# A change to a kernel

A Trainium2 kernel in Tile for eight cores. Each change is traced through the code before it is run; then its result is given, and at the end why.

## The inputs

From the reference program:

~~~python
kernel_name = 'mk_xattn_ffn_d1_seqx_r8_fab4b9'
~~~

The reference program's inputs, by name, type and shape, before any split over the cores:

~~~text
x: bfloat16 [32, 64, 512]
ctx_4096: bfloat16 [32, 64, 512]
L0_ffn_gate_w: bfloat16 [16, 512]
L0_ffn_w_gate_up: bfloat16 [16, 256, 512]
L0_ffn_w_down: bfloat16 [16, 512, 128]
L0_ffn_shared_w_gate_up: bfloat16 [1024, 512]
L0_ffn_shared_w_down: bfloat16 [512, 512]
~~~

## The kernel

This version passes the check below.

~~~python
import ml_dtypes
import numpy as np
from concourse import mybir
from concourse.libnrt import PhysicalAddress, get_dma_mask_from_physical, logical_to_physical_core_id
F32 = mybir.dt.float32
F32R = mybir.dt.float32r
BF = mybir.dt.bfloat16
ACT = mybir.ActivationFunctionType
ALU = mybir.AluOpType
AX = mybir.AxisListType
def input_shard_spec():
    return {
        "x": (("core_a", "core_b", "hbm"), None, None),
        "ctx_4096": (("core_a", "core_b", "hbm"), None, None),
    }
def _round_r(a):
    u = np.ascontiguousarray(a, np.float32).view(np.uint32).astype(np.uint64)
    u = (u + 0x7FF + ((u >> 12) & 1)) & 0xFFFFF000
    return u.astype(np.uint32).view(np.float32)
def _dft(n):
    t = np.arange(n)
    re = [np.cos(2 * np.pi * f * t / n) for f in range(n // 2 + 1)]
    im = [-np.sin(2 * np.pi * f * t / n) for f in range(n // 2 + 1)]
    fwd = np.array(re + im[1 : n // 2])
    swp = np.array(im + re[1 : n // 2])
    s = np.full(n // 2 + 1, 2.0)
    s[0] = s[-1] = 1.0
    c = np.array([s[f] * re[f] / n for f in range(n // 2 + 1)])
    sn = np.array([-s[f] * im[f] / n for f in range(n // 2 + 1)])
    m1 = np.concatenate([c, c[1 : n // 2]])
    m2 = np.concatenate([sn, -sn[1 : n // 2]])
    return fwd, swp, m1, m2
def _consts():
    fwd, swp, m1, m2 = _dft(64)
    two = lambda a: np.kron(np.eye(2), a)
    fq, fs = two(fwd.T), two(swp.T)
    i1, i2 = two(m1), two(m2)
    fw, sw, n1, n2 = _dft(128)
    wf = np.concatenate([fw.T[:64], fw.T[:64]])
    ext = np.zeros((64, 128))
    ext[np.arange(64), np.arange(64)] = 1
    ext[63, 64:] = 1
    vb, vc = ext @ fw.T, ext @ sw.T
    vb, vc = np.concatenate([vb, vb]), np.concatenate([vc, vc])
    z = np.zeros((128, 64))
    g1 = np.concatenate([z, n1[:, :64], z], 1)
    g2 = np.concatenate([z, -n2[:, :64], z], 1)
    first = np.concatenate([fq, fs, i1, i2], 1)
    rest = np.concatenate([vb, vc, wf, g1, g2, np.eye(128)], 1)
    return _round_r(first), _round_r(rest)
class Bank:
    def __init__(self):
        self.users, self.slot, self.busy = 0, None, {}
class Step:
    def __init__(self, eng, dur, fn, deps, banks, prio):
        self.eng, self.dur, self.fn, self.deps, self.banks, self.prio = eng, dur, fn, deps, banks, prio
        self.end = None
class Plan:
    def __init__(self, nbanks):
        self.steps, self.made, self.free = [], {}, [0.0] * nbanks
    def at(self, key, t):
        s = Step("DMA", 0, None, [], [], 0)
        s.end = t
        self.made.setdefault(key, []).append(s)
    def add(self, eng, dur, prio, fn, r="", w="", banks=()):
        deps = [s for k in r.split() for s in self.made[k]]
        s = Step(eng, dur, fn, deps, list(banks), prio)
        s.slack = 2 * prio if prio < 100 else 500 if eng == "PE" else 200 if prio < 300 else 350
        if eng == "PE" and 400 <= prio < 1000:
            s.prio, s.slack = prio - 440, 300
        for b in s.banks:
            b.users += 1
        for k in w.split():
            self.made.setdefault(k, []).append(s)
        self.steps.append(s)
    def order(self, t0):
        free = dict.fromkeys(("PE", "ACT", "DVE", "POOL", "WIRE"), t0)
        todo, out = list(self.steps), []
        while todo:
            best = None
            for s in todo:
                if any(d.end is None for d in s.deps):
                    continue
                t = free[s.eng]
                for d in s.deps:
                    lag = (0 if s.eng == "PE" else 50) if d.eng == s.eng else 215 if d.eng == "PE" else (
                        260 if s.eng == "PE" else 140)
                    if s.eng == "PE" and 60 <= s.prio < 100 and t > 24000:
                        lag += 300
                    t = max(t, d.end + lag)
                for b in s.banks:
                    for e, d in b.busy.items():
                        if e != s.eng:
                            t = max(t, d + (220 if e == "PE" else 110))
                need = sum(b.slot is None for b in s.banks)
                if need:
                    m = sorted(self.free)[need - 1]
                    if m == float("inf"):
                        continue
                    t = max(t, m)
                k = (t + s.slack, s.prio)
                if best is None or k < best[0]:
                    best = (k, s)
            s = best[1]
            t = best[0][0] - s.slack
            for b in s.banks:
                if b.slot is None:
                    b.slot = min(range(len(self.free)), key=lambda i: self.free[i])
                    self.free[b.slot] = float("inf")
                b.users -= 1
            s.end = free[s.eng] = t + s.dur * (1.6 if s.eng == "PE" and t < 13600 else 1)
            for b in s.banks:
                b.busy[s.eng] = s.end
                if b.users == 0:
                    self.free[b.slot] = s.end + 110
            todo.remove(s)
            out.append((t, s))
        return out
def kernel(tc, ins, outs):
    nc = tc.nc
    out = outs[0]
    x, ctx = ins["x"], ins["ctx_4096"]
    c1, c2 = _consts()
    c1d = nc.inline_tensor(c1, name="dft_first")
    c2d = nc.inline_tensor(c2, name="dft_rest")
    sel = np.zeros((16, 16, 128), ml_dtypes.bfloat16)
    sel[np.arange(16), np.arange(16)] = 1.0
    seld = nc.inline_tensor(sel.reshape(16, 2048), name="expert_sel")
    with tc.sbuf_pool(name="const", bufs=1) as cp, tc.sbuf_pool(name="work", bufs=1) as wp, \
            tc.psum_pool(name="psum", bufs=1) as pp:
        xt = cp.tile([128, 2, 512], BF, name="xt")
        ct = cp.tile([128, 2, 512], BF, name="ct")
        k1 = cp.tile([128, 512], F32R, name="k1")
        k2 = cp.tile([128, 128 * 3 + 192 * 2 + 128], F32R, name="k2")
        xv = x.rearrange("(p b) s d -> (b s) p d", p=2)
        cv = ctx.rearrange("(p b) s d -> (b s) p d", p=2)
        selt = cp.tile([16, 16, 128], BF, name="selt")
        fz = cp.tile([128, 256], BF, name="fz")
        nc.vector.memset(fz[:], 0.0)
        warm = cp.tile([128, 1], F32, name="warm")
        with tc.manual_schedule(engines={mybir.EngineType.Activation, mybir.EngineType.SP}):
            nc.sync.dma_start(out=xt[:, 0], in_=xv[:, 0])
            nc.scalar.dma_start(out=ct[:, 0], in_=cv[:, 0])
            nc.sync.dma_start(out=k1[:, 0:256].bitcast(F32), in_=c1d[:, 0:256])
            nc.scalar.activation(warm[:], fz[:, 0:1], ACT.Exp)
            nc.scalar.dma_start(out=k1[:, 256:512].bitcast(F32), in_=c1d[:, 256:512])
            nc.scalar.dma_start(out=ct[:, 1], in_=cv[:, 1])
            nc.sync.dma_start(out=xt[:, 1], in_=xv[:, 1])
            nc.sync.dma_start(out=k2[:].bitcast(F32), in_=c2d[:, :])
            nc.scalar.dma_start(out=selt[:], in_=seld[:, :].rearrange("e (f p) -> e f p", f=16))
        fq, fs, i1, i2 = (k1[:, j * 128 : (j + 1) * 128] for j in range(4))
        vb, vc, wf = (k2[:, j * 128 : (j + 1) * 128] for j in range(3))
        g1, g2 = k2[:, 384:576], k2[:, 576:768]
        identr = k2[:, 768:896]
        gwt_b = cp.tile([128, 4, 16], BF, name="gwt_b")
        wg = cp.tile([128, 4, 4096], BF, name="wg")
        wd = cp.tile([128, 1, 8192], BF, name="wd")
        sg = cp.tile([128, 4, 1024], BF, name="sg")
        sd = cp.tile([128, 4, 512], BF, name="sd")
        gu, dn = ins["L0_ffn_w_gate_up"], ins["L0_ffn_w_down"]
        nc.sync.dma_start_transpose(gwt_b[:], ins["L0_ffn_gate_w"][:, :])
        nc.sync.dma_start_transpose(sg[:], ins["L0_ffn_shared_w_gate_up"][:, :])
        nc.sync.dma_start_transpose(sd[:], ins["L0_ffn_shared_w_down"][:, :])
        for j in range(4):
            nc.sync.dma_start_transpose(
                wg[:, :, j * 1024 : (j + 1) * 1024], gu[4 * j : 4 * j + 4].rearrange("e i h -> (e i) h"))
            nc.sync.dma_start_transpose(
                wd[:, :, j * 2048 : (j + 1) * 2048], dn[4 * j : 4 * j + 4].rearrange("e h i -> (e h) i"))
        cts = nc.dram_tensor("combine_rows", [16, 128], BF)
        plan = Plan(6)
        for key, t in (("x0", 11050), ("c0", 11650), ("k1", 11900), ("k1b", 12300), ("c1", 12950), ("x1", 13300), ("k2", 14400),
                       ("selt", 15000), ("gwb", 15500), ("sg", 17700), ("sd", 19800), ("wg0", 23600), ("wd0", 25400),
                       ("wg1", 29200), ("wd1", 31200), ("wg2", 35200), ("wd2", 37200), ("wg3", 41200), ("wd3", 43200)):
            plan.at(key, t)
        bank = [pp.tile([128, 512], F32, name=f"bank{i}") for i in range(6)]
        x1 = [pp.tile([128, 512], F32, name=f"x1_{p}") for p in range(2)]
        add = plan.add
        V, A, G, T = nc.vector, nc.scalar, nc.gpsimd, nc.tensor
        vec = lambda n, fast=False: 70 + n * (0.53 if fast else 1.04)
        act = lambda n: 70 + n * 0.84
        mmr = lambda n: 45 + n * 0.52
        mhalf = cp.tile([128, 1], F32, name="mhalf")
        G.memset(mhalf[:], -0.5)
        identb = cp.tile([128, 128], BF, name="identb")
        gwt = cp.tile([128, 4, 16], F32R, name="gwt")
        add("POOL", 230, 60, lambda: G.tensor_copy(identb[:], identr.bitcast(F32)), "k2", "identb")
        add("POOL", 180, 200, lambda: G.tensor_copy(gwt[:], gwt_b[:]), "gwb", "gwt")
        def new(name, shape, dt=F32):
            return wp.tile(shape, dt, name=name)
        def stats(p, n, src, r, pr):
            st, mv, rs = new(f"st{p}{n}", [128, 6]), new(f"mv{p}{n}", [128, 2]), new(f"rs{p}{n}", [128, 1])
            add("DVE", 602, pr, lambda: V.bn_stats(st[:], src), r, f"st{p}{n}")
            add("DVE", 75, pr, lambda: V.bn_aggr(mv[:], st[:]), f"st{p}{n}", f"mv{p}{n}")
            add("DVE", 70, pr, lambda: V.tensor_scalar(out=rs[:], in0=mv[:, 1:2], scalar1=1e-5, scalar2=None, op0=ALU.add),
                f"mv{p}{n}", f"ve{p}{n}")
            add("POOL", 505, pr, lambda: G.tensor_tensor(out=rs[:], in0=rs[:], in1=mhalf[:], op=ALU.pow),
                f"ve{p}{n}", f"rs{p}{n}")
            return mv, rs
        def attend(p):
            pr = 10 if p == 0 else 500
            ctr = new(f"ctr{p}", [128, 512], F32R)
            if p == 0:
                add("ACT", 520, pr, lambda: A.copy(ctr[:], ct[:, p]), f"c{p}", f"ctr{p}")
            else:
                add("DVE", 330, pr, lambda: V.tensor_copy(ctr[:], ct[:, p]), f"c{p}", f"ctr{p}")
            mv, rs = stats(p, 0, xt[:, p], f"x{p}", pr)
            q, fr = new(f"q{p}", [128, 512], F32R), new(f"fr{p}", [128, 128], F32R)
            add("DVE", 400, pr, lambda: V.tensor_scalar(out=q[:], in0=xt[:, p], scalar1=mv[:, 0:1], scalar2=None,
                                                        op0=ALU.subtract), f"mv{p}0", f"q{p}")
            add("DVE", 200, pr, lambda: V.tensor_scalar(out=fr[:], in0=fq.bitcast(F32), scalar1=rs[:], scalar2=None,
                                                        op0=ALU.mult), f"rs{p}0 k1", f"fr{p}")
            pv = new(f"pv{p}", [128, 2, 2, 2, 256], F32R)
            kbc = pv[:, 1].rearrange("c a b n -> c a (b n)").bitcast(F32)
            prd = pv[:, 0].rearrange("c a b n -> c a (b n)")
            for h in range(2):
                sl = slice(256 * h, 256 * h + 256)
                kb, qb = Bank(), Bank()
                def keys(kb=kb, sl=sl):
                    for i, f in enumerate((fq, fs)):
                        T.matmul(bank[kb.slot][:, 256 * i : 256 * i + 256], f, ctr[:, sl], start=True, stop=True)
                add("PE", 2 * mmr(256), pr + 1, keys, f"ctr{p} k1", f"kp{p}{h}", [kb])
                add("PE", mmr(256), pr, lambda qb=qb, sl=sl: T.matmul(
                    bank[qb.slot][:, 0:256], fr[:], q[:, sl], start=True, stop=True), f"q{p} fr{p}", f"qa{p}{h}", [qb])
                add("ACT", act(512), pr, lambda h=h, kb=kb: A.copy(kbc[:, h], bank[kb.slot][:]), f"kp{p}{h}", f"kbc{p}{h}", [kb])
                add("DVE", 602, pr, lambda sl=sl, h=h, qb=qb: V.tensor_tensor(
                    out=prd[:, :, sl], in0=bank[qb.slot][:, 0:256].unsqueeze(1).to_broadcast([128, 2, 256]),
                    in1=kbc[:, h].rearrange("c (i n) -> c i n", i=2), op=ALU.mult),
                    f"qa{p}{h} kbc{p}{h}", f"pr{p}{h}", [qb])
            m8, d8, nm = new(f"m8{p}", [128, 8, 8]), new(f"d8{p}", [128, 8, 8]), new(f"nm{p}", [128, 8])
            ee, mk, z = new(f"ee{p}", [128, 8, 64]), new(f"mk{p}", [128, 8, 64]), new(f"z{p}", [128, 8])
            w, wt = new(f"w{p}", [128, 8, 64], F32R), new(f"wt{p}", [128, 512], F32R)
            vbc = new(f"vbc{p}", [128, 2, 2, 512])
            cb_ = [Bank(), Bank()]
            co = lambda h: bank[cb_[h].slot][:, 0:256].rearrange("c (g t) -> c g t", g=4)
            for h in range(2):
                for c in range(2):
                    def corr(h=h, c=c):
                        o, cb = bank[cb_[h].slot][:, 128 * c : 128 * c + 128], 2 * h + c
                        T.matmul(o, prd[:, 0, cb * 128 : cb * 128 + 128], i1, start=True, stop=False)
                        T.matmul(o, prd[:, 1, cb * 128 : cb * 128 + 128], i2, start=False, stop=True)
                    add("PE", 2 * mmr(128), pr, corr, f"pr{p}{h} k1b", f"co{p}{h}", [cb_[h]])
            for h in range(2):
                g4 = slice(4 * h, 4 * h + 4)
                def top(h=h):
                    for g in range(4):
                        V.max(out=m8[:, 4 * h + g], in_=co(h)[:, g])
                add("DVE", 524, pr, top, f"co{p}{h}", f"m8{p}{h}", [cb_[h]])
                add("DVE", 75, pr - 40, lambda g4=g4: V.tensor_scalar(
                    out=nm[:, g4], in0=m8[:, g4, 0], scalar1=-1.0, scalar2=None, op0=ALU.mult), f"m8{p}{h}", f"nm{p}{h}")
                for u in range(2):
                    def expo(h=h, u=u):
                        for g in (2 * u, 2 * u + 1):
                            A.activation(ee[:, 4 * h + g], co(h)[:, g], ACT.Exp, bias=nm[:, 4 * h + g : 4 * h + g + 1])
                    add("ACT", 397, pr + h, expo, f"nm{p}{h} co{p}{h}", f"ee{p}{h}", [cb_[h]])
            add("DVE", 135, pr - 40, lambda: V.tensor_tensor(
                out=d8[:], in0=m8[:], in1=nm[:].unsqueeze(2).to_broadcast([128, 8, 8]), op=ALU.add), f"nm{p}0 nm{p}1", f"d8{p}")
            add("ACT", 150, pr - 40, lambda: A.activation(d8[:], d8[:], ACT.Exp), f"d8{p}", f"e8{p}")
            def norm():
                V.reduce_sum(z[:], d8[:], axis=AX.X)
                V.reciprocal(z[:], z[:])
            add("DVE", 270, pr + 1, norm, f"e8{p}", f"z{p}")
            for h in range(2):
                g4 = slice(4 * h, 4 * h + 4)
                add("DVE", 335, pr + 3 - 3 * h, lambda g4=g4, h=h: V.tensor_tensor(
                    out=mk[:, g4], in0=co(h), in1=m8[:, g4, 7:8].to_broadcast([128, 4, 64]), op=ALU.is_ge),
                    f"m8{p}{h}", f"mk{p}{h}", [cb_[h]])
                far = p == 1 or h == 0
                add("POOL" if far else "DVE", 570 if far else 335, pr + 2, lambda g4=g4, e=G if far else V: e.tensor_tensor(
                    out=mk[:, g4], in0=mk[:, g4], in1=z[:, g4].unsqueeze(2).to_broadcast([128, 4, 64]), op=ALU.mult),
                    f"z{p} mk{p}{h}", f"mz{p}{h}")
                add("DVE", 335, pr, lambda g4=g4: V.tensor_tensor(out=w[:, g4], in0=mk[:, g4], in1=ee[:, g4], op=ALU.mult),
                    f"mz{p}{h} ee{p}{h}", f"w{p}{h}")
            for b in range(2):
                for i, f in enumerate((vb, vc)):
                    k = Bank()
                    add("PE", mmr(512), pr + 35, lambda b=b, f=f, k=k: T.matmul(
                        bank[k.slot][:], f[b * 64 : b * 64 + 64], ctr[b * 64 : b * 64 + 64], start=True, stop=True),
                        f"ctr{p} k2" + ((f" vcp{2 * b + i - 1}" if b + i else " pv000") if p else ""), f"vp{p}{b}{i}", [k])
                    add("ACT", act(512), pr + 100, lambda b=b, i=i, k=k: A.copy(vbc[:, b, i], bank[k.slot][:]),
                        f"vp{p}{b}{i}", f"vbc{p}{b}" + (f" vcp{2 * b + i}" if p else ""), [k])
            add("PE", 280, pr + 30, lambda: T.matmul(x1[p][:], identb[:], xt[:, p], start=True, stop=True),
                f"identb x{p} w{p}0", f"res{p}")
            for h in range(2):
                sl = slice(256 * h, 256 * h + 256)
                k, s = Bank(), [Bank(), Bank()]
                def trans(h=h, k=k):
                    for c in range(2):
                        T.matmul(bank[k.slot][:, 128 * c : 128 * c + 128],
                                 w[:, 4 * h + 2 * c : 4 * h + 2 * c + 2, :].rearrange("c b t -> c (b t)"), identr,
                                 start=True, stop=True)
                add("PE", 2 * mmr(128), pr, trans, f"w{p}{h} k2", f"wp{p}{h}", [k])
                add("ACT", act(256), pr, lambda sl=sl, k=k: A.copy(wt[:, sl], bank[k.slot][:, 0:256]),
                    f"wp{p}{h}", f"wt{p}{h}", [k])
                for b in range(2):
                    add("PE", mmr(256), pr, lambda b=b, s=s, sl=sl: T.matmul(
                        bank[s[b].slot][:, 0:256], wf[b * 64 : b * 64 + 64], wt[b * 64 : b * 64 + 64, sl],
                        start=True, stop=True), f"wt{p}{h}", f"ws{p}{h}{b}", [s[b]])
                for b in range(2):
                    if h + b < 2:
                        add("DVE", 602, pr, lambda s=s, b=b, h=h, sl=sl: V.tensor_tensor(
                            out=pv[:, h, b], in0=bank[s[b].slot][:, 0:256].unsqueeze(1).to_broadcast([128, 2, 256]),
                            in1=vbc[:, b, :, sl], op=ALU.mult), f"ws{p}{h}{b} vbc{p}{b}", f"pv{p}{h}{b}", [s[b]])
                    else:
                        wsb = new(f"wsb{p}", [128, 256])
                        add("ACT", act(256), pr, lambda s=s, b=b, wsb=wsb: A.copy(wsb[:], bank[s[b].slot][:, 0:256]),
                            f"ws{p}{h}{b}", f"wsb{p}", [s[b]])
                        add("POOL", 1220, pr, lambda b=b, h=h, sl=sl, wsb=wsb: G.tensor_tensor(
                            out=pv[:, h, b], in0=wsb[:].unsqueeze(1).to_broadcast([128, 2, 256]),
                            in1=vbc[:, b, :, sl], op=ALU.mult), f"wsb{p} vbc{p}{b}", f"pv{p}{h}{b}")
            for turn, (h, b) in enumerate(((1, 0), (0, 0), (0, 1), (1, 1))):
                def back(b=b, h=h):
                    lo, sl = 64 - 64 * b, slice(256 * h, 256 * h + 256)
                    for i, g in enumerate((g1, g2)):
                        T.matmul(x1[p][:, sl], g[:, lo : lo + 128], pv[:, h, b, i], start=False,
                                 stop=(b == 1 and i == 1), skip_group_check=True)
                add("PE", 2 * mmr(256), pr, back, f"pv{p}{h}{b} res{p}" + "".join(f" bk{p}{k}" for k in range(turn)),
                    f"xa{p} bk{p}{turn}")
            mv1, rs1 = stats(p, 1, x1[p][:], f"xa{p}", pr)
            ng, dg = new(f"ng{p}", [128, 1]), new(f"dg{p}", [128, 128], F32R)
            xc = new(f"xc{p}", [128, 512], F32R)
            xTr, xTb = new(f"xTr{p}", [128, 4, 128], F32R), new(f"xTb{p}", [128, 4, 128], BF)
            add("DVE", 70, pr, lambda: V.tensor_scalar(out=ng[:], in0=mv1[:, 0:1], scalar1=-1.0, scalar2=None, op0=ALU.mult),
                f"mv{p}1", f"ng{p}")
            add("DVE", 200, pr, lambda: V.tensor_scalar(out=dg[:], in0=identr.bitcast(F32), scalar1=rs1[:], scalar2=None,
                                                        op0=ALU.mult), f"rs{p}1", f"dg{p}")
            for h in range(2):
                sl = slice(256 * h, 256 * h + 256)
                k = Bank()
                add("ACT", act(256) + 60, pr, lambda sl=sl: A.activation(xc[:, sl], x1[p][:, sl], ACT.Identity, bias=ng[:]),
                    f"ng{p}", f"xc{p}{h}")
                def trans2(h=h, k=k):
                    for c in range(2):
                        cb = 2 * h + c
                        T.matmul(bank[k.slot][:, 128 * c : 128 * c + 128], xc[:, cb * 128 : cb * 128 + 128], dg[:],
                                 start=True, stop=True)
                add("PE", 2 * mmr(128), pr, trans2, f"xc{p}{h} dg{p}", f"tp{p}{h}", [k])
                tp = lambda k=k: bank[k.slot][:, 0:256].rearrange("c (k t) -> c k t", k=2)
                add("ACT", act(256), pr, lambda h=h, tp=tp: A.copy(xTb[:, 2 * h : 2 * h + 2], tp()),
                    f"tp{p}{h}", f"xTb{p}", [k])
                add("DVE", 335, pr + 1, lambda h=h, tp=tp: V.tensor_copy(xTr[:, 2 * h : 2 * h + 2], tp()),
                    f"tp{p}{h} xTb{p}", f"xTr{p}", [k])
            return xTr, xTb
        def route(p, xTr):
            pr = 50 if p == 0 else 550
            lb, tb = Bank(), Bank()
            def logits():
                for cb in range(4):
                    T.matmul(bank[lb.slot][:, 0:16], xTr[:, cb], gwt[:, cb], start=(cb == 0), stop=(cb == 3))
            add("PE", 300, pr, logits, f"xTr{p} gwt", f"lp{p}", [lb])
            lg, r8, nm = new(f"lg{p}", [128, 16]), new(f"r8{p}", [128, 8]), new(f"rn{p}", [128, 1])
            ex, cu, sm = new(f"ex{p}", [128, 16]), new(f"cu{p}", [128, 16]), new(f"sm{p}", [128, 1])
            cm, cT = new(f"cm{p}", [128, 16], F32R), new(f"cT{p}", [16, 128], BF)
            cbt = new(f"cbt{p}", [128, 16, 128], BF)
            def best():
                V.tensor_copy(lg[:], bank[lb.slot][:, 0:16])
                V.max(out=r8[:], in_=lg[:])
                V.tensor_scalar(out=nm[:], in0=r8[:, 0:1], scalar1=-1.0, scalar2=None, op0=ALU.mult)
            add("DVE", 330, pr, best, f"lp{p}", f"rm{p}", [lb])
            add("ACT", 200, pr, lambda: A.activation(ex[:], lg[:], ACT.Exp, bias=nm[:]), f"rm{p}", f"re{p}")
            def combine():
                V.scalar_tensor_tensor(out=cu[:], in0=lg[:], scalar=r8[:, 1:2], in1=ex[:],
                                       op0=ALU.is_ge, op1=ALU.mult, accum_out=sm[:])
                V.reciprocal(sm[:], sm[:])
                V.tensor_scalar(out=cm[:], in0=cu[:], scalar1=sm[:], scalar2=None, op0=ALU.mult)
            add("DVE", 560, pr, combine, f"re{p}", f"cm{p}")
            add("PE", 150, pr, lambda: T.matmul(bank[tb.slot][0:16, 0:128], cm[:], identr, start=True, stop=True),
                f"cm{p} k2", f"tq{p}", [tb])
            add("DVE", 200, pr, lambda: V.tensor_copy(cT[:], bank[tb.slot][0:16, 0:128]), f"tq{p}", f"cT{p}", [tb])
            if p == 1:
                add("ACT", 745, pr, lambda: A.dma_start(out=cts[:, :], in_=cT[:]), f"cT{p}", "store")
                add("WIRE", 2000, pr, lambda: None, "store", "stored")
                add("ACT", 745, pr, lambda: A.dma_start(
                    out=cbt[:].rearrange("c e t -> c (e t)"), in_=cts[:, :].rearrange("e t -> (e t)").partition_broadcast(128)),
                    "stored", "load")
                add("WIRE", 3600, pr, lambda: None, "load", " ".join(f"cbt{p}{h}" for h in range(4)))
                return cbt
            for h in range(4):
                k = Bank()
                def spread(h=h, k=k):
                    for e in range(4):
                        T.matmul(bank[k.slot][:, 128 * e : 128 * e + 128], selt[:, 4 * h + e], cT[:], start=True, stop=True)
                add("PE", 280, pr + h, spread, f"cT{p} selt", f"sp{p}{h}", [k])
                add("ACT", act(512), pr + h, lambda h=h, k=k: A.copy(
                    cbt[:, 4 * h : 4 * h + 4], bank[k.slot][:].rearrange("c (e t) -> c e t", e=4)),
                    f"sp{p}{h}", f"cbt{p}{h}", [k])
            return cbt
        def ffn(p, xTb, cbt):
            base = 100 if p == 0 else 1000
            acts = [new(f"a{p}{j}", [128, 2, 128], BF) for j in range(10)]
            hb = Bank()
            for j in range(10):
                pr, c = base + 10 * j, (j - 2) // 2
                k, box = Bank(), {}
                gv = lambda i, k=k: bank[k.slot][:].rearrange("c (u g t) -> c u g t", u=2, g=2)[:, :, i]
                for u in range(2):
                    def hidden(u=u, j=j, k=k):
                        n = 2 * j + u
                        for gate in range(2):
                            for i in range(4):
                                if n < 4:
                                    l = sg[:, i, gate * 512 + n * 128 : gate * 512 + n * 128 + 128]
                                else:
                                    o = (n - 4) * 256 + gate * 128
                                    l = wg[:, i, o : o + 128]
                                T.matmul(bank[k.slot][:, 256 * u + 128 * gate : 256 * u + 128 * gate + 128], l, xTb[:, i],
                                         start=(i == 0), stop=(i == 3))
                    add("PE", 540, pr, hidden, f"xTb{p} " + ("sg" if j < 2 else f"wg{c}"), f"gp{p}{j}", [k])
                def gate_(box=box, gv=gv):
                    box["th"] = wp.tile([128, 2, 128], F32, name="th", bufs=4)
                    A.activation(box["th"][:], gv(0), ACT.Tanh, scale=0.5)
                add("ACT", 290, pr, gate_, f"gp{p}{j}", f"th{p}{j}", [k])
                def silu(box=box, gv=gv):
                    box["t1"] = wp.tile([128, 2, 128], F32, name="t1", bufs=4)
                    V.scalar_tensor_tensor(out=box["t1"][:], in0=box["th"][:], scalar=1.0, in1=gv(0), op0=ALU.add, op1=ALU.mult)
                add("DVE", 340, pr, silu, f"th{p}{j}", f"t1{p}{j}", [k])
                def glu(box=box, gv=gv, j=j):
                    if j < 2:
                        o = acts[j]
                    else:
                        o = box["g"] = wp.tile([128, 2, 128], BF, name="glu", bufs=6)
                    V.scalar_tensor_tensor(out=o[:], in0=box["t1"][:], scalar=0.5, in1=gv(1), op0=ALU.mult, op1=ALU.mult)
                add("DVE", 340, pr, glu, f"t1{p}{j}", f"gl{p}{j}", [k])
                if j >= 2:
                    add("DVE", 205, pr, lambda box=box, j=j: V.tensor_tensor(
                        out=acts[j][:], in0=box["g"][:], in1=cbt[:, 2 * j - 4 : 2 * j - 2], op=ALU.mult),
                        f"gl{p}{j} cbt{p}{c}", f"a{p}{j}")
                else:
                    plan.made[f"a{p}{j}"] = plan.made[f"gl{p}{j}"]
            for j in range(10):
                pr, c = base + 10 * j, (j - 2) // 2
                for h in range(1 if p == 0 else 2):
                    def down(j=j, h=h):
                        for u in range(2):
                            n = 2 * j + u
                            r = sd[:, n] if n < 4 else wd[:, 0, (n - 4) * 512 : (n - 3) * 512]
                            if p == 0:
                                T.matmul(x1[p][:], acts[j][:, u], r, start=False, stop=(n == 19), skip_group_check=True)
                            elif h == 0:
                                T.matmul(bank[hb.slot][:, 0:256], acts[j][:, u], r[:, 0:256], start=(n == 0), stop=(n == 19))
                            else:
                                T.matmul(x1[p][:, 256:512], acts[j][:, u], r[:, 256:512], start=False, stop=(n == 19),
                                         skip_group_check=True)
                    wk = ("sd" if j < 2 else f"wd{c}") + (f" dn{p}{h}{j - 1}" if j else "")
                    if p == 0:
                        add("PE", 540, pr + 25, down, f"a{p}{j} {wk} xa{p}", f"dn{p}0 dn{p}{h}{j}")
                    else:
                        add("PE", 280, 2000 + 100 * h + j, down, f"a{p}{j} {wk} gp{p}7", f"dn{p}{h} dn{p}{h}{j}", [hb] if h == 0 else [])
            if p == 0:
                add("ACT", act(512), 90, lambda: A.copy(res[0][:], x1[0][:]), "dn00", "res_0")
            else:
                x1s = new("x1s", [128, 256])
                add("ACT", act(256), 600, lambda: A.copy(x1s[:], x1[1][:, 0:256]), "xa1", "x1s")
                add("DVE", 340, 90, lambda: V.tensor_tensor(out=res[1][:], in0=bank[hb.slot][:, 0:256], in1=x1s[:], op=ALU.add),
                    "dn10 x1s", "res_1", [hb])
                add("ACT", act(256), 90, lambda: A.copy(res[2][:], x1[1][:, 256:512]), "dn11", "res_2")
        widths = (512, 256, 256)
        res = [cp.tile([128, n], BF, name=f"res{i}") for i, n in enumerate(widths)]
        every = [cp.tile([128, 8, n], BF, name=f"every{i}") for i, n in enumerate(widths)]
        outv = out.rearrange("(r p b) s d -> p (b s) r d", r=8, p=2)
        dst = [outv[0], outv[1][:, :, 0:256], outv[1][:, :, 256:512]]
        def gather(cc, i):
            for arm in tc.SwitchCoreId([mybir.EngineType.Pool, mybir.EngineType.SP], n=128):
                rank = arm.logical % 8
                if rank:
                    target = logical_to_physical_core_id(arm.logical - rank, arm.node_id_4)
                    to = PhysicalAddress.from_phys(target)
                    cc.remote_dma(every[i][:, rank], res[i][:], remote_sem=cc.sems[i], pid=to.pnc,
                                  routing_id=to.rid,
                                  dma_engine_mask=get_dma_mask_from_physical(arm.pa.phys, target))
                else:
                    if i == 0:
                        cc.wait_entry_barrier(synchronizes=[e[:] for e in every])
                    nc.sync.dma_start(out=dst[i][:, 0], in_=res[i][:])
                    cc.wait_inc(cc.sems[i], 3 * 16 + 4 * 8, acquire=[every[i][:]])
                    nc.sync.dma_start(out=dst[i][:, 1:8], in_=every[i][:, 1:8])
        tr0 = attend(0)
        cbt0 = route(0, tr0[0])
        ffn(0, tr0[1], cbt0)
        tr1 = attend(1)
        cbt1 = route(1, tr1[0])
        ffn(1, tr1[1], cbt1)
        order = plan.order(9000.0)
        warm_until = plan.made["res1"] + plan.made["gp00"]
        marks = {plan.made[f"res_{i}"][0]: i for i in range(3)}
        pe_free, warming, share = 9500.0, True, 0.63
        with tc.manual_schedule(engines={mybir.EngineType.PE, mybir.EngineType.DVE, mybir.EngineType.Activation,
                                         mybir.EngineType.Pool}):
            def emit(t, s):
                nonlocal pe_free, warming, share
                if s.eng == "PE":
                    warming = warming and s not in warm_until
                    if warming:
                        gap = t - pe_free + (120 if 16500 < t < 20500 and t - pe_free > 200 else 0)
                        for _ in range(int(share * gap / 135)):
                            T.matmul(x1[1][:, 0:256], fz[:, 0:128], fz[:], start=True, stop=True)
                        share = 1.0 if t < 20500 else 0.9
                    pe_free = s.end
                s.fn()
            late = next(n for n, (t, _) in enumerate(order) if t > 44500)
            for t, s in order[:late]:
                emit(t, s)
            with tc.collective(replica_groups=[list(range(8))], shared_outs=[e[:] for e in every], sems=3) as cc:
                for t, s in order[late:]:
                    emit(t, s)
                    if s in marks:
                        gather(cc, marks[s])
~~~

## The check

Each version is built for the chip and then run in the instruction-level simulator with its race detector on. The run must end, and the outputs must be finite and agree with the reference within bounds. A version can fail by a data race, a semaphore race, a deadlock, NaN or inf, wrong values, a read of memory that it has not written, or a refusal by the build. The simulator fills memory that was never written with NaN and refuses most reads of bytes that still belong to an earlier tile. Tile gives a tile its slot at its first write; tiles of one tag take their slots in the order in which the code first writes them, while other ready work may be reordered; a deadlock over slots is found when the kernel is built. The race detector takes semaphore waits and drains, with what follows from them, as order. Queue order serves between TensorE's matmuls and transposes, except in the row-tile case below; on another engine it does not order a compute instruction's write after an earlier compute instruction's read, whatever the distance. It also counts as data races, when nothing orders them, two engines on one PSUM bank and 32-partition quadrant, reads included; two matmuls from different row tiles of one tiling mode into one bank and quadrant; and two Pool instructions in which different Q7 cores both read or both write the same 16 partitions, the cores being counted from each operand's start partition. A wait on an engine's compute instruction covers its earlier compute instructions. Most reads of SBUF or PSUM bytes last written under another tensor's name are refused, padding included.

## Change 1, to the kernel above

~~~diff
--- before.py
+++ after.py
@@ -218,7 +218,7 @@
                 def keys(kb=kb, sl=sl):
                     for i, f in enumerate((fq, fs)):
                         T.matmul(bank[kb.slot][:, 256 * i : 256 * i + 256], f, ctr[:, sl], start=True, stop=True)
-                add("PE", 2 * mmr(256), pr + 1, keys, f"ctr{p} k1", f"kp{p}{h}", [kb])
+                add("PE", 2 * mmr(256), pr + 1, keys, f"ctr{p} k1" + (f" qa{p}0" if h else ""), f"kp{p}{h}", [kb])
                 add("PE", mmr(256), pr, lambda qb=qb, sl=sl: T.matmul(
                     bank[qb.slot][:, 0:256], fr[:], q[:, sl], start=True, stop=True), f"q{p} fr{p}", f"qa{p}{h}", [qb])
                 add("ACT", act(512), pr, lambda h=h, kb=kb: A.copy(kbc[:, h], bank[kb.slot][:]), f"kp{p}{h}", f"kbc{p}{h}", [kb])
@@ -258,7 +258,7 @@
             def norm():
                 V.reduce_sum(z[:], d8[:], axis=AX.X)
                 V.reciprocal(z[:], z[:])
-            add("DVE", 270, pr + 1, norm, f"e8{p}", f"z{p}")
+            add("DVE", 320, pr - 40, norm, f"e8{p}", f"z{p}")
             for h in range(2):
                 g4 = slice(4 * h, 4 * h + 4)
                 add("DVE", 335, pr + 3 - 3 * h, lambda g4=g4, h=h: V.tensor_tensor(
@@ -417,7 +417,7 @@
                     if j < 2:
                         o = acts[j]
                     else:
-                        o = box["g"] = wp.tile([128, 2, 128], BF, name="glu", bufs=6)
+                        o = box["g"] = wp.tile([128, 2, 128], BF, name="glu", bufs=12)
                     V.scalar_tensor_tensor(out=o[:], in0=box["t1"][:], scalar=0.5, in1=gv(1), op0=ALU.mult, op1=ALU.mult)
                 add("DVE", 340, pr, glu, f"t1{p}{j}", f"gl{p}{j}", [k])
                 if j >= 2:
~~~

### Trace

1. The diff, hunk by hunk.
 - Hunk 1: the `keys` step for h=1 gains a dependency on key `qa{p}0`. It touches plan ordering on PE; no new operand, bank, or index.
 - Hunk 2: `norm` has duration 270→320 and priority `pr + 1`→`pr - 40`. Tiles `z{p}` and `d8{p}` keep their operands.
 - Hunk 3: tag `glu` goes from bufs=6 to bufs=12; each slot is [128, 2, 128] BF = 512 bytes per partition.

2. Hunk 1, key existence. `add` evaluates `self.made[k] for k in r.split()` at once, so `qa{p}0` must be made before h=1's `keys` is added. In trip h=0 the order is `keys` (kp{p}0), then the q matmul with w=`qa{p}0`, then kbc, then prd. In trip h=1 `keys` reads `ctr{p} k1 qa{p}0`; `qa00` exists for p=0 and `qa10` for p=1. For h=0 the suffix is empty. No KeyError arises.

3. Hunk 1, cycle in the plan. Does `qa{p}0` depend on anything of h=1? Its deps are `q{p} fr{p}`, coming from `mv{p}0`, `rs{p}0`, `k1`, and from x. None comes from a `kp` key. The graph stays acyclic. Bank allocation: six plan banks, each held from first user to last. h=0's kb is freed by the kbc copy, qb by prd. The new dep only delays h=1's kb, so fewer banks are held early in attend. Could `order` reach `best = None`? That needs all remaining ready steps to want a bank with none free. Held banks at p=0's start: kb0, qb0, possibly qb1, kb1, and the `vp` banks (which need k2 at 14400). Holder kb is released by an ACT copy needing no bank; vp banks likewise by ACT copies. qb is released by prd, which needs kbc{h}, which needs kb{h}. With h=1 delayed, qb1 can be held while kb1 is unallocated: qb0 is always taken by then, but kb0 and the vp banks drain by themselves, so a slot returns. For p=1 the FFN banks of p=0 drain through tanh, silu and glu, whose later glu-to-acts steps need only cbt0, already bank-free. For j≥2 `gl` itself does not need cbt. No stuck state is visible.

4. Hunk 1 on hardware order. PE instructions under `manual_schedule` are emitted in plan order; all waits come from Tile's tracking of accesses. Bank slots may be assigned differently, but `bank` tiles are fixed and dependencies are tracked per access. Slot reuse in the plan comes only after the last user in emission order, as `b.users` decrements upon choice. Can a closing zero-region problem appear? `co` holds start=True into columns 0:128, stop, then 128:256; both groups are closed in sequence. The open groups are x1[p] and hb, unaffected by bank sharing since hb owns its slot until its last user. `lp` is one atomic function.

5. Hunk 2. `norm` reads `d8` after `e8{p}`, the ACT exp. Priority for p=0: 10−40=−30, slack −60; p=1: 460, slack 350 for DVE (prio ≥300), same as with 501. For p=0 its key gets t−60 rather than t+22. It is chosen only if its dep has an end, so emission still follows the exp. `z` is read by `mz`, which depends on `z{p}`. Within `norm` the reciprocal reads what reduce_sum wrote on DVE; the Trainium skill says a same-engine read-after-write needs a semaphore, and Tile generates it, as these are ordinary traced operations. In-place `z` reciprocal is the same instruction as before.

6. Could a negative slack break emission? `t = best[0][0] - s.slack` restores t exactly up to float rounding. Steps with `pr - 40` such as `nm` already yield −60. The `order` list need not be sorted by t; `late` takes the first t > 44500, and marks need to fall after `late`. p=0's res_0 depends on dn00, needing wd3 at 43200 or later plus PE steps: ten downs, the last wd3 pair 2×540 → about 44280+, then ACT lag 215.

7. Step 6's figure followed further. wg3 hidden steps at 41200 precede; j=9's down starts no earlier than 43200, as does j=8's: 43200+260+540+540=44540, plus 215 gives ACT t ≥ 44755 > 44500. The added 300 lag is irrelevant. Since res_0 itself exceeds 44500, `late` is at or before it, and res_1, res_2 follow p=1's downs, which need the same wd3: h=0 and h=1 downs at 280 each. 43200+260+560=44020, +215=44235, a bound below 44500.

8. Would res_1 precede `late`? PE also runs p=0's 1080, and the downs of p=1 have prio 2000+ at the same slack 500, so on a tie p=0 goes first by prio; cbt1's 3600 wire and dn1's `gp17` delay p=1 further. The diff does not move those materially.

9. Hunk 3. Growth 6×512=3072 bytes per partition. Tallying the large tiles: const: xt, ct 4096; k1 2048; k2 3584; selt 4096; fz 512; wg 32768; wd 16384; sg 8192; sd 4096; res 2048; every 16384; about 94.5 KiB with small ones. Work per p: ctr, q 4096; fr 512; pv 8192; ee, mk, w, wt 8192; vbc 8192; wsb 1024; xc, xTr, xTb 5120; dg 512; cbt 4096; acts 5120; m8, d8 512; about 45 KiB, twice 90. th and t1 8 KiB, glu 6 KiB, x1s 1 KiB. Near 200 KiB, against roughly 208 usable: summed in bytes next.

10. Const: 4096+2048+3584+4096+512+32768+16384+8192+4096+2048+16384=94208; gwt_b 128, gwt 256, identb 256, warm, mhalf: about 94976. Work per p: 4096+512+8192+8192+8192+1024+5120+512+4096+5120+512=45568, plus small tiles under 1 KiB: about 46300, twice 92600. Shared 8192+6144+1024=15360. Total about 202900, limit about 212,800; some 10 KB remain, beyond padding of small tiles (about 40 at 32 bytes).

11. More glu slots only relax first-write waits; p=0 and p=1 give 16 writes over 12. The riskiest new order is h=1 `keys` after `qa{p}0`, closed by `qa{p}0` depending only on `q` and `fr`. Forecast: it runs and agrees.

Verdict before the run: it passes the check (chance of passing: 88 in 100).

### Result

The version passed the check.

## Why change 1 passed

A near version deadlocked:

~~~text
concourse.bass_interp.DeadlockException: Deadlock detected!
Tile glu_1191 (needed by I-1192, InstTensorScalarPtr from kernel.py::421) is waiting for a slot of tag 'glu' (without tag= or offset=, a tile's tag is its name) of pool 'work' (bufs=6); all of that tag's slots are held by glu_1068, glu_1090, glu_1103, glu_1135, glu_1147, glu_1169.
If the tiles on a line above must be live at the same time, raise bufs= for their tag or give some of them another tag.
Core 0, ins I-1197, InstTensorTensor from kernel.py::424 deadlocked waiting for instruction I-1192, InstTensorScalarPtr from kernel.py::421 to start in instruction I-1197
[cut]
~~~

From that version to this one:

~~~diff
--- before.py
+++ after.py
@@ -259,5 +259,5 @@
                 V.reduce_sum(z[:], d8[:], axis=AX.X)
                 V.reciprocal(z[:], z[:])
-            add("DVE", 270, pr + 1, norm, f"e8{p}", f"z{p}")
+            add("DVE", 320, pr - 40, norm, f"e8{p}", f"z{p}")
             for h in range(2):
                 g4 = slice(4 * h, 4 * h + 4)
@@ -418,5 +418,5 @@
                         o = acts[j]
                     else:
-                        o = box["g"] = wp.tile([128, 2, 128], BF, name="glu", bufs=6)
+                        o = box["g"] = wp.tile([128, 2, 128], BF, name="glu", bufs=12)
                     V.scalar_tensor_tensor(out=o[:], in0=box["t1"][:], scalar=0.5, in1=gv(1), op0=ALU.mult, op1=ALU.mult)
                 add("DVE", 340, pr, glu, f"t1{p}{j}", f"gl{p}{j}", [k])
~~~

The easiest place to break is the tag `glu`, shared by both passes: `for j in range(10)` writes it for j = 2 to 9, eight tiles a pass and sixteen in all.

`glu` writes a tile needing only `t1{p}{j}`; the multiply that reads it also waits for `cbt{p}{c}`. Glu steps can therefore run ahead of the multiplies. Both are DVE steps, and `tc.manual_schedule` keeps DVE in plan order.

The near run shows the danger with `bufs=6`: six tiles held all slots, and `I-1192`, an `InstTensorScalarPtr`, needed a seventh. The message has `I-1197`, an `InstTensorTensor`, waiting for `I-1192` to start. `I-1197`, from line 424, is the `cbt` multiply, the step that releases a `glu` tile, and it waits behind that write. The deciding rule, from the message, is that a first write waits, when all of its tag's slots are held, until a tile of that tag is released.

`wp.tile([128, 2, 128], BF, name="glu", bufs=12)` admits all eight of one pass unreleased, plus four left from the other. Not every plan is safe by count, since sixteen exceeds twelve; the check shows this plan fits. The kernel before change 1 passed with six, so the need depends on the plan's order. The repair also moves `norm`, so the run does not separate its two lines, but only `bufs=12` adds slots. The added slots cost 6 × 512 = 3072 bytes per partition.

The message pins the shortage; which pass held the six is not printed, likely p=1.

On a chip. No chip run of this version is shown, and a pass in the simulator leaves that open.

The trace in hindsight. The forecast was right, but step 11 only noted that more slots "relax first-write waits" and counted 16 writes over 12. It never asked how many `glu` tiles are unreleased before a multiply in DVE order, which is the real risk. Step 3 had the needed fact, "For j≥2 `gl` itself does not need cbt", and used it only for PSUM banks.

False: step 9, "about 94.5 KiB". The const tiles it lists sum to 94208 bytes, 92 KiB, as step 10 itself adds up; with the small tiles it is just under 93 KiB.

Step 8, "The diff does not move those materially", was a guess at the plan. The pass settles the space doubt, and that the emitted order completes.

To carry over. When a change reorders a computed plan under `manual_schedule`, count for each rotating tag the tiles still unreleased at each first write, in the order of the engine that runs both that write and the releasing step, and compare with `bufs`.
